# A change to a kernel

A Trainium2 kernel in raw Bass. Each change is traced through the code before it is run; then its result is given, and at the end why.

## The inputs

From the reference program:

~~~python
kernel_name = 'mk_sandwich_d2_jaxref_r4_b7c72c'
~~~

The reference program's inputs, by name, type and shape:

~~~text
L0_attn_x: float32 [8, 512, 512]
L0_ffn_factors: float32 [8, 512, 512]
L0_ffn_bias: float32 [512]
L1_attn_norm_scale: float32 [512]
L1_attn_split_scale: float32 [512]
L1_attn_Wq: float32 [512, 512]
L1_attn_Wk: float32 [128, 512]
L1_attn_Wv: float32 [128, 512]
L1_attn_Wo: float32 [512, 512]
L1_ffn_gate_w: float32 [1408, 512]
L1_ffn_up_w: float32 [1408, 512]
L1_ffn_down_w: float32 [512, 1408]
L1_ffn_gate_s: float32 [1408]
L1_ffn_up_s: float32 [1408]
L1_ffn_down_s: float32 [512]
~~~

## The kernel

This version passes the check below. Parts that the changes do not touch are left out, as marked.

~~~python
from contextlib import ExitStack
import concourse.bass as bass
from concourse import mybir
P = 128
B = 8
N = 512
T = N // P
HEADS = 8
GROUPS = 2
DH = 64
HPG = HEADS // GROUPS
INTER = 1408
IT = INTER // P
RANK = 8
EPS = 1e-5
# ... lines 16 to 26 left out
def rows_of(dram, b):
    if isinstance(b, int):
        return dram[b, :, :].rearrange("(t p) n -> p t n", p=P)
    return dram[bass.ds(b, 1), :, :].rearrange("a (t p) n -> p (a t) n", p=P)
def blocks_of(row):
    return row.rearrange("p (t c) -> p t c", t=T)
def products(nc, out, pairs):
    for n, (lhsT, rhs) in enumerate(pairs):
        last = nc.tensor.matmul(out, lhsT, rhs, start=(n == 0), stop=(n == len(pairs) - 1))
# ... lines 36 to 56 left out
def row_scales(nc, s, pool, mv, ve, rs, shift, exponent, step, at):
    nc.gpsimd.tensor_scalar(ve, mv[:, :, 1], EPS, None, ALU.add)
    nc.gpsimd.tensor_scalar(shift, mv[:, :, 0], -1.0, None, ALU.mult).then_inc(step, 1)
    pool.wait_ge(step, at + 1)
    nc.gpsimd.tensor_tensor(rs, ve, exponent, ALU.pow).then_inc(step, 1)
    pool.wait_ge(step, at + 2)
    return nc.gpsimd.tensor_tensor(shift, shift, rs, ALU.mult)
def column_attention(nc, s, x_in, factors):
    with ExitStack() as ctx:
        def sb(name, shape, dt=F32):
            return ctx.enter_context(nc.sbuf_tensor(name, shape, dt))
        def sem(name):
            return s.stack.enter_context(nc.semaphore("a0_" + name))
# ... lines 70 to 76 left out
        prob = sb("prob", [P, T, N])
# ... lines 78 to 80 left out
        mv = sb("mv", [P, T, 2])
        ve = sb("ve", [P, T])
        rs = sb("rs", [P, T])
        shift = sb("shift", [P, T])
# ... lines 85 to 95 left out
        x_loaded = [sem("x_loaded0"), sem("x_loaded1")]
        factor_loaded, factor_used = sem("factor_loaded"), sem("factor_used")
        own_bn, stats = sem("own_bn"), sem("stats")
        pool_step, scales = sem("pool_step"), sem("scales")
# ... lines 100 to 108 left out
        def _(sp):
            def load_x(b, p):
                dst = s.x[:, b * T:(b + 1) * T, :] if isinstance(b, int) else s.x[:, bass.ds(b * T, T), :]
# ... lines 112 to 125 left out
        def _(pool):
# ... lines 127 to 131 left out
            def lo_of(b, p, t):
                pool.wait_ge(xh_ready, b * T + t + 1)
                nc.gpsimd.tensor_tensor(xl[:, p, t, :], xn[:, p, t, :], xh[:, p, t, :].bitcast(F32),
                                        ALU.subtract).then_inc(xl_ready, 1)
# ... lines 136 to 143 left out
            def add(b, t):
# ... lines 145 to 168 left out
        def _(act):
            act.sem_inc(ctx_normed, T)
            def exp(b, p, t):
# ... lines 172 to 174 left out
                nc.scalar.activation(prob[:, t, :], score[t % 2][:, :], ACT.Exp,
                                     bias=neg_max[:, p * T + t:p * T + t + 1], scale=1.0,
                                     accum_out=row_sum[:, p * T + t:p * T + t + 1]).then_inc(exp_ready, 1)
            def hi_of(b, p, g, first):
# ... lines 179 to 181 left out
                dst = (xth if g < T else pth)[:, p, :, (g % T) * P:(g % T + 1) * P]
                nc.scalar.copy(dst, blocks_of(turned[g % 2][:, :])).then_inc(hi_ready, 1)
            def norm(b, t):
# ... lines 185 to 187 left out
                nc.scalar.activation(normed[:, t % 2, :], context[t][:, :], ACT.Identity,
                                     bias=oshift[:, t:t + 1], scale=ors[:, t:t + 1]).then_inc(ctx_normed, 1)
# ... lines 190 to 202 left out
        def _(dve):
# ... lines 204 to 213 left out
            def normalised(b, p, tiles):
                if tiles[0] == 0:
                    dve.wait_ge(scales, b + 1)
                for t in tiles:
                    nc.vector.tensor_scalar(xn[:, p, t, :], tile_of(s.x, b * T + t), mv[:, t, 0:1],
                                            rs[:, t:t + 1], ALU.subtract, ALU.mult).then_inc(xn_ready, 1)
# ... lines 220 to 231 left out
            def lo_of(b, p, g):
                dve.wait_ge(hi_ready, b * 8 + g + 1)
                at = slice((g % T) * P, (g % T + 1) * P)
                hi, lo = ((xth, xtl) if g < T else (pth, ptl))
                nc.vector.tensor_tensor(lo[:, p, :, at], blocks_of(turned[g % 2][:, :]),
                                        hi[:, p, :, at].bitcast(F32), ALU.subtract).then_inc(lo_ready, 1)
# ... lines 238 to 249 left out
            def body(b, p, first, last):
                for t in range(T):
# ... lines 252 to 259 left out
                    if t == 1 and not first:
                        dve.wait_ge(factor_loaded, b * 16 + 16)
                        dve.wait_ge(factor_used, b)
                        nc.vector.tensor_tensor(s.factor_sum[:, :, :], s.factor_sum[:, :, :], factor[:, :, :],
                                                ALU.add).then_inc(factor_used, 1)
# ... lines 265 to 276 left out
        def _(pe):
# ... lines 278 to 287 left out
            def turn(b, p, g, first):
# ... lines 289 to 294 left out
                for k in range(T):
                    at = slice(k * P, (k + 1) * P)
                    src = xn[:, p, g, at] if g < T else prob[:, g - T, at]
# ... lines 298 to 314 left out
                        contexts(b - 1, 1 - p, t)
                    turn(b, p, T + t, first)
# ... lines 317 to 323 stand in the diff
        def sem(name):
            return s.stack.enter_context(nc.semaphore("f0_" + name))
        mh = sb("mh", [P, T, N], F32R)
        ml = sb("ml", [P, T, N], F32R)
# ... lines 328 to 334 left out
        mv = sb("mv2", [P, T, 2])
        ve = sb("ve2", [P, T])
        rs = sb("rs2", [P, T])
        shift = sb("shift2", [P, T])
# ... lines 339 to 343 left out
        turned = [ctx.enter_context(nc.psum_tensor(f"turned2_{i}", [P, N], F32)) for i in range(2)]
        mix = [ctx.enter_context(nc.psum_tensor(f"mix{i}", [P, N], F32)) for i in range(T)]
        bias_loaded, weights = sem("bias_loaded"), sem("weights")
        own_bn, stats = sem("own_bn"), sem("stats")
        pool_step, scales = sem("pool_step"), sem("scales")
        xn_ready, turn_ready, hi_ready, lo_ready = (
            sem("xn_ready"), sem("turn_ready"), sem("hi_ready"), sem("lo_ready"))
        mix_ready, mixed_ready, own_obn, ostats, opool, oscales = (
            sem("mix_ready"), sem("mixed_ready"), sem("own_obn"), sem("ostats"), sem("opool"), sem("oscales"))
        normed_ready, added = sem("normed_ready"), sem("added")
        stored = sem("stored")
        block = ctx.enter_context(nc.Block())
# ... lines 356 to 365 stand in the diff
        def _(pool):
            pool.sem_inc(added, 2)
            def scales_of(b):
                if not (isinstance(b, int) and b == 0):
                    pool.wait_ge(xn_ready, b * T)
                wait_alone(pool, s, stats, b + 1)
                row_scales(nc, s, pool, mv, ve[:, :], rs[:, :], shift[:, :], s.minus_half[:, :],
                           pool_step, b * 2).then_inc(scales, 1)
            def output_scales(b):
                wait_alone(pool, s, ostats, b + 1)
                row_scales(nc, s, pool, omv, ove[:, :], ors[:, :], oshift[:, :], s.minus_half[:, :],
                           opool, b * 2).then_inc(oscales, 1)
            def add(b, t):
                pool.wait_ge(normed_ready, b * T + t + 1 + T)
                x = tile_of(s.x, b * T + t)
                nc.gpsimd.tensor_tensor(x, x, normed[:, t % 2, :], ALU.add).then_inc(added, 1)
# ... lines 382 to 398 left out
        def _(act):
            act.sem_inc(normed_ready, T)
            def normalised(b, p):
# ... lines 402 to 404 left out
                for t in range(T):
                    nc.scalar.activation(xn[:, p, t, :], tile_of(s.x, b * T + t), ACT.Identity,
                                         bias=shift[:, t:t + 1], scale=rs[:, t:t + 1]).then_inc(xn_ready, 1)
            def hi_of(b, p, t, first):
# ... lines 409 to 411 left out
                nc.scalar.copy(xth[:, p, :, t * P:(t + 1) * P],
                               blocks_of(turned[t % 2][:, :])).then_inc(hi_ready, 1)
            def norm(b, t):
                if t == 0:
                    act.wait_ge(oscales, b + 1)
# ... lines 417 to 429 stand in the diff
            for b in (B - 2, B - 1):
                for t in range(T):
                    norm(b, t)
        @block.vector
        def _(dve):
# ... lines 435 to 447 left out
            def lo_of(b, p, t):
                dve.wait_ge(hi_ready, b * T + t + 1)
                at = slice(t * P, (t + 1) * P)
                nc.vector.tensor_tensor(xtl[:, p, :, at], blocks_of(turned[t % 2][:, :]),
                                        xth[:, p, :, at].bitcast(F32), ALU.subtract).then_inc(lo_ready, 1)
            def mixed_of(b, t):
# ... lines 454 to 457 left out
                nc.vector.scalar_tensor_tensor(out=mixed[:, t, :], in0=mix[t][:, :], scalar=RANK ** -0.5,
                                               in1=bias_rows[:, :], op0=ALU.mult, op1=ALU.add).then_inc(mixed_ready, 1)
# ... lines 460 to 468 left out
                last.then_inc(ostats, 1)
            dve.sem_inc(mixed_ready, T)
# ... lines 471 to 479 stand in the diff
                    if t < 2 and not last:
                        tile_stats(b + 1, 2 * t)
                        tile_stats(b + 1, 2 * t + 1)
                        if t == 1:
                            stats_of(b + 1)
# ... lines 485 to 490 stand in the diff
            for t in range(T):
                mixed_of(B - 1, t)
# ... lines 493 to 495 left out
        def _(pe):
# ... lines 497 to 504 left out
            def mixes(b, p, t):
                if t == 0:
                    pe.wait_ge(weights, 2)
# ... lines 508 to 510 left out
                products(nc, mix[t][:, :],
                         [(l[:, p, k, at], r[:, k, :])
                          for k in range(T) for l, r in ((xth, mh), (xtl, mh), (xth, ml))]).then_inc(mix_ready, 1)
# ... lines 514 to 522 left out
def prepare(nc, s):
    s.identity = s.stack.enter_context(nc.sbuf_tensor("identity", [P, P], F32))
    s.minus_half = s.stack.enter_context(nc.sbuf_tensor("minus_half", [P, T], F32))
    s.minus_one = s.stack.enter_context(nc.sbuf_tensor("minus_one", [P, T], F32))
    s.eps_rms = s.stack.enter_context(nc.sbuf_tensor("eps_rms", [P, T], F32))
    s.plus_half = s.stack.enter_context(nc.sbuf_tensor("plus_half", [P, T], F32))
    s.waits_passed = s.stack.enter_context(nc.semaphore("waits_passed"))
    zeroed = s.stack.enter_context(nc.semaphore("identity_zeroed"))
# ... lines 531 to 542 left out
UNITS = HEADS * T
# ... lines 544 to 546 left out
NAMES = ["q1", "q2", "q3", "h0", "h1", "wo0", "wo1", "h2", "h3", "wo2", "wo3", "k", "v", "q0"]
SPLIT = [name for name in NAMES if name[0] != "w"]
def side_schedule():
    shares, end = [], {}
    waiting = [(name, {"h": 1, "v": 3 * T * T}.get(name[0], 3 * T)) for name in NAMES]
    at = 0
    for u in range(UNITS):
        shares.append([])
        room = SHARE_BESIDE_OUT if (u - OUT_LAG) % T < 2 else SHARE
        while waiting and room > 0:
            name, count = waiting[0]
# ... lines 558 to 564 stand in the diff
            shares[u].append((name, at, at + step, at + step == count))
            room -= step * cost
            at += step
            if at == count:
                end[name] = u
                waiting.pop(0)
                at = 0
# ... lines 572 to 579 stand in the diff
AHEAD = sum(name[0] in "hkv" or name == "q0" for name in NAMES)
WO = [END[f"wo{t}"] for t in range(T)]
# ... lines 582 to 599 left out
    return [name for name in NAMES if END[name] + lag == u and side_runs(name, first, last, drain)]
def side_runs(name, first, last, drain):
# ... lines 602 to 608 stand in the diff
        def sem(name):
            return s.stack.enter_context(nc.semaphore("a1_" + name))
        def bank(name):
            return ctx.enter_context(nc.psum_tensor("g_" + name, [P, N], F32))
        KV = GROUPS * DH
        wqh, wql = sb("wqh", [P, T, N], F32R), sb("wql", [P, T, N], F32R)
# ... lines 615 to 639 stand in the diff
        neg_max, row_sum, inv_sum = sb("neg_max", [P, 4]), sb("row_sum", [P, 4]), sb("inv_sum", [P, 4])
        score = [bank("score0"), bank("score1")]
# ... lines 642 to 653 stand in the diff
        turn_ready, hi_ready, lo_ready = sem("turn_ready"), sem("hi_ready"), sem("lo_ready")
        out_ready, part_ready, sum_ready = sem("out_ready"), sem("part_ready"), sem("sum_ready")
# ... lines 656 to 659 left out
        block = ctx.enter_context(nc.Block())
        def is_first(b):
# ... lines 662 to 674 stand in the diff
            def body(b, p, first, last):
                if not last:
                    if not first:
                        sp.wait_ge(h_ready, b * T)
                        sp.wait_ge(x_loaded[1 - p], (b + 1 - (1 - p)) * 8)
                    sp.dma_start(x[:, 1 - p, :, :], rows_of(x_in, b + 1)).then_inc(x_loaded[1 - p], 16)
# ... lines 681 to 686 stand in the diff
            sp.wait_ge(stored, B * 16)
            sp.dma_start(res[:, :, :], rows_of(x_in, B - 1)).then_inc(res_loaded, 16)
            store(B - 1)
            sp.wait_ge(stored, B * 16 + 16)
        @block.gpsimd
        def _(pool):
# ... lines 693 to 699 stand in the diff
                        pool.wait_ge(kept_ready, b)
# ... lines 701 to 728 stand in the diff
                at = u % 4
                nc.gpsimd.tensor_scalar(prob[:, at, :], prob[:, at, :], inv_sum[:, at:at + 1],
                                        1.0, ALU.mult, ALU.mult).then_inc(prob_ready, 1)
            def lo_of_output(b, m):
                pool.wait_ge(oh_ready, b * T + m + 1)
                nc.gpsimd.tensor_tensor(ol[:, m, :], out_sum[:, m, :], oh[:, m, :].bitcast(F32),
                                        ALU.subtract).then_inc(ol_ready, 1)
            def residual(b, p, t):
# ... lines 737 to 739 left out
                wait_alone(pool, s, kept_ready, b + 1)
                nc.gpsimd.tensor_scalar(xn[:, t % 2, :], res[:, t, :], kept[:, p, 0, t:t + 1],
                                        kept[:, p, 1, t:t + 1], ALU.mult, ALU.add).then_inc(xn_ready, 1)
            def output_scales(b):
                wait_alone(pool, s, ostats, b + 1)
                row_scales(nc, s, pool, omv, ove[:, :], ors[:, :], oshift[:, :], s.minus_half[:, :],
                           opool, b * 2).then_inc(oscales, 1)
            def add(b, t):
# ... lines 748 to 754 stand in the diff
                if u > 0 or not first:
                    if not drain or u == 0:
                        normalise(b * UNITS + u - 1, u + 3)
                for m, at in enumerate(CONVERT):
                    if at + 1 == u and not drain:
                        lo_of_output(b, m)
                    if at + 1 - UNITS == u and not first:
# ... lines 762 to 766 left out
                if u in ADD and not first:
                    add(b - 1, ADD.index(u))
# ... lines 769 to 780 left out
        def _(act):
            def h_of(b, p, t):
                if t == 0:
                    act.wait_ge(scales, b + 1)
                nc.scalar.activation(h[:, t % 2, :], x[:, p, t, :], ACT.Identity, bias=hshift[:, t:t + 1],
                                     scale=hs[:, t:t + 1]).then_inc(h_ready, 1)
            def hi_of(b, p, name):
                act.wait_ge(side_ready, side_use(b, name) + 1)
                src = side[side_at(name)]
# ... lines 790 to 800 left out
                else:
                    last = nc.scalar.copy(v[:, 1 - p, :, :, 0:DH],
                                          src[:, :].rearrange("p (t g d) -> p t g d", t=T, g=GROUPS))
                last.then_inc(side_hi, 1)
            def exp(g, u, first):
# ... lines 806 to 809 left out
                nc.scalar.activation(prob[:, at, :], score[u % 2][:, :], ACT.Exp, bias=neg_max[:, at:at + 1],
                                     scale=1.0, accum_out=row_sum[:, at:at + 1]).then_inc(exp_ready, 1)
            def v_lo_of(head, hd):
                act.wait_ge(out_ready, head + 1)
                nc.scalar.copy(v_lo_part[:, hd % 2, :], output[hd % 2][HALF[1], :]).then_inc(part_ready, 1)
            def norm(b, t):
                if t == 0:
# ... lines 817 to 833 stand in the diff
                g = b * UNITS + u
                turn_u = u - TURN_LAG
                if not (first and turn_u < 0) and not (drain and turn_u >= 0):
# ... lines 837 to 840 left out
                    nc.scalar.copy(pth[:, (turn_u // T) % 2, :, at * P:(at + 1) * P],
                                   blocks_of(turned[turn_u % 2][:, :])).then_inc(hi_ready, 1)
# ... lines 843 to 852 left out
                if u in H and not last and not drain:
# ... lines 854 to 861 left out
        def _(dve):
            def stats_of(b, p, t):
                if t == 0:
                    dve.wait_ge(x_loaded[p], (b - p) * 8 + 16)
# ... lines 866 to 876 left out
            def lo_of(b, p, name):
                dve.wait_ge(side_hi, side_split(b, name))
                src = side[side_at(name)]
                if name[0] == "h":
                    cols = slice(int(name[1]) * P, (int(name[1]) + 1) * P)
                    last = nc.vector.tensor_tensor(htl[:, :, cols], blocks_of(src[:, :]),
                                                   hth[:, :, cols].bitcast(F32), ALU.subtract)
                elif name[0] == "q":
                    m = int(name[1])
                    for e, half in enumerate(HALF):
                        last = nc.vector.tensor_tensor(q[HALF[1 - e], 2 * m + e, :], src[half, :],
                                                       q[half, 2 * m + e, :].bitcast(F32), ALU.subtract)
                elif name == "k":
                    for g in range(GROUPS):
                        for half in HALF:
                            last = nc.vector.tensor_tensor(kl[half, 1 - p, g, :], src[HALF[g], :],
                                                           kh[HALF[g], 1 - p, g, :].bitcast(F32), ALU.subtract)
                else:
                    last = nc.vector.tensor_tensor(v[:, 1 - p, :, :, DH:],
                                                   src[:, :].rearrange("p (t g d) -> p t g d", t=T, g=GROUPS),
                                                   v[:, 1 - p, :, :, 0:DH].bitcast(F32), ALU.subtract)
                last.then_inc(side_free, 1)
            def total_of(b, use, t):
# ... lines 900 to 902 left out
                nc.vector.tensor_tensor(total[:, t, :], side[side_at(f"wo{t}")][:, :], xn[:, t % 2, :],
                                        ALU.add).then_inc(total_ready, 1)
                dve.wait_ge(total_ready, b * T + t + 1 + 2)
                nc.vector.bn_stats(obn[:, t, :], total[:, t, :]).then_inc(side_free, 1)
# ... lines 907 to 911 left out
            def sum_of(b, hd):
# ... lines 913 to 916 left out
                nc.vector.tensor_tensor(out_sum[HALF[hd % 2], m % T, :], output[hd % 2][HALF[0], :],
                                        v_lo_part[:, hd % 2, :], ALU.add).then_inc(sum_ready, 1)
            def hi_of_output(b, m):
                dve.wait_ge(sum_ready, b * HEADS + 2 * m + 2)
                nc.vector.tensor_copy(oh[:, m, :], out_sum[:, m, :]).then_inc(oh_ready, 1)
# ... lines 922 to 949 stand in the diff
                    dve.wait_ge(scored, g + 1)
                    at = u % 4
# ... lines 952 to 957 left out
                for name in side_done(u, first, last, drain, 2):
                    if name in SPLIT:
                        lo_of(b, p, name)
                turn_u = u - TURN_LAG
                if not (first and turn_u < 0) and not (drain and turn_u >= 0):
# ... lines 963 to 965 left out
                    nc.vector.tensor_tensor(ptl[:, at, :, cols], blocks_of(turned[turn_u % 2][:, :]),
                                            pth[:, at, :, cols].bitcast(F32), ALU.subtract).then_inc(lo_ready, 1)
# ... lines 968 to 989 left out
        def _(pe):
# ... lines 991 to 993 left out
            def turn_h(b, use, t):
                side_bank(use)
                pe.wait_ge(h_ready, b * T + t + 1)
# ... lines 997 to 1002 left out
            def side_share(b, name, start, end, done):
# ... lines 1004 to 1008 left out
                if name == "k" and start == 0:
                    pe.wait_ge(side_free, side_use(b, "h3") + 1)
                if name == "wo0" and start == 0:
                    pe.wait_ge(ol_ready, (b + 1) * T)
                for m in range(start, end):
                    k, n, bank_cols = m // 3 % T, m % 3, slice(0, N)
                    if name == "v":
                        cols = bank_cols = slice(m // (3 * T) * P, (m // (3 * T) + 1) * P)
                        pairs = split(hth[:, k, cols], htl[:, k, cols], wvh[:, k, :], wvl[:, k, :])
                    elif name == "k":
                        pairs = split(wkh[:, k, :], wkl[:, k, :], hth[:, k, :], htl[:, k, :])
                    else:
                        cols = slice(int(name[-1]) * P, (int(name[-1]) + 1) * P)
                        pairs = (split(wqh[:, k, cols], wql[:, k, cols], hth[:, k, :], htl[:, k, :])
                                 if name[0] == "q" else
                                 split(oh[:, k, cols], ol[:, k, cols], woh[:, k, :], wol[:, k, :]))
                    last = nc.tensor.matmul(out[:, bank_cols], *pairs[n], start=(k == 0 and n == 0),
                                            stop=(k == T - 1 and n == 2))
                if done:
# ... lines 1028 to 1035 stand in the diff
                turn_u = u - TURN_LAG
                if not (first and turn_u < 0) and not (drain and turn_u >= 0):
# ... lines 1038 to 1040 left out
                    for k in range(T):
                        cols = slice(k * P, (k + 1) * P)
                        mm = nc.tensor.transpose(turned[turn_u % 2][:, cols], prob[:, turn_u % 4, cols],
# ... lines 1044 to 1071 left out
                for name, start, end, done in side_works(u, first, last, drain):
                    side_share(b, name, start, end, done)
            def body(b, p, first, last):
                for u in range(UNITS):
# ... lines 1076 to 1079 left out
INNER_PAIRS = IT + T // 2
def turn_bank(p, t):
# ... lines 1082 to 1087 stand in the diff
            return ctx.enter_context(nc.sbuf_tensor("f_" + name, shape, dt))
        def sem(name):
            return s.stack.enter_context(nc.semaphore("f1_" + name))
        def bank(name):
            return ctx.enter_context(nc.psum_tensor("f_" + name, [P, N], F32))
# ... lines 1093 to 1099 stand in the diff
        hidden = sb("hidden", [P, 2, N])
        hh, hl = sb("hh", [P, 2, N], F32R), sb("hl", [P, 2, N], F32R)
        y = sb("y", [P, T, N])
        lo_max, lo_column, lo_row = sb("lo_max", [P, IT]), sb("lo_column", [P, 1]), sb("lo_row", [1, P])
        lo_most, lo_counts = sb("lo_most", [1, 1]), sb("lo_counts", [1, 1], I32)
        bn, mv = sb("bn", [P, T, 6]), sb("mv", [P, T, 2])
        ve, rs, shift = sb("ve", [P, T]), sb("rs", [P, T]), sb("shift", [P, T])
        obn, omv = sb("obn", [P, T, 6]), sb("omv", [P, T, 2])
# ... lines 1108 to 1117 stand in the diff
            sem("gate_ready"), sem("up_ready"), sem("silu_ready"), sem("hidden_ready"))
        hh_ready, hl_ready, down_used = sem("hh_ready"), sem("hl_ready"), sem("down_used")
# ... lines 1120 to 1123 left out
        block = ctx.enter_context(nc.Block())
        def is_first(b):
# ... lines 1126 to 1136 stand in the diff
                    sp.dma_start(raw[i % 2][:, j, :], src[i, :, :]).then_inc(raw_loaded[i % 2], 16)
            sp.wait_ge(wl_ready, IT)
            sp.dma_start(x[:, 1, :, :], rows_of(x_in, 1)).then_inc(x_loaded[1], 16)
            sp.wait_ge(lo_step, 2)
            sp.dma_start(lo_row[:, :], lo_column[:, :]).then_inc(lo_turned, 16)
            def store(b, p):
                sp.wait_ge(added, (b + 2) * T)
                sp.dma_start(rows_of(out, b), x[:, p, :, :]).then_inc(stored, 16)
            def body(b, p, first, last):
                if not first:
                    store(b - 1, 1 - p)
                if not last and not first:
                    sp.wait_ge(stored, b * 16)
                    sp.dma_start(x[:, 1 - p, :, :], rows_of(x_in, b + 1)).then_inc(x_loaded[1 - p], 16)
            over_batches(sp, body)
            store(B - 1, (B - 1) % 2)
            sp.wait_ge(stored, B * 16)
        @block.gpsimd
        def _(pool):
            def scales_of(b):
# ... lines 1157 to 1159 left out
                row_scales(nc, s, pool, mv, ve[:, :], rs[:, :], shift[:, :], s.minus_half[:, :],
                           pool_step, b * 2).then_inc(scales, 1)
            def lo_of_hidden(b, i, at):
                pool.wait_ge(hh_ready, b * IT + i + 1)
                nc.gpsimd.tensor_tensor(hl[:, at, :], hidden[:, at, :], hh[:, at, :].bitcast(F32),
                                        ALU.subtract).then_inc(hl_ready, 1)
# ... lines 1166 to 1169 left out
            def add(b, p, t):
                pool.wait_ge(normed, b * T + t + 1)
                nc.gpsimd.tensor_tensor(x[:, p, t, :], x[:, p, t, :], y[:, t, :], ALU.add).then_inc(added, 1)
# ... lines 1173 to 1191 left out
        def _(act):
            def normalised(b, p):
# ... lines 1194 to 1196 left out
                for t in range(T):
                    nc.scalar.activation(xn[:, t, :], x[:, p, t, :], ACT.Identity, bias=shift[:, t:t + 1],
                                         scale=rs[:, t:t + 1]).then_inc(xn_ready, 1)
            def hi_of_xt(b, t, bank_of):
                if t == 0 and not is_first(b):
                    act.wait_ge(up_ready, b * IT)
                act.wait_ge(turn_ready, b * T + t + 1)
                nc.scalar.copy(xth[:, :, t * P:(t + 1) * P],
                               blocks_of(inner[bank_of(t)][:, :])).then_inc(th_ready, 1)
            def silu_of(b, p, i, first):
                act.wait_ge(gate_ready, b * IT + i + 1)
                if not (first and i < 2):
                    act.wait_ge(hidden_ready, b * IT + i - 1)
# ... lines 1210 to 1221 left out
            def body(b, p, first, last):
                for i in range(IT):
                    if first:
                        act.wait_ge(raw_loaded[i % 2], (i // 2 + 1) * 48)
                        nc.scalar.copy(wh[:, i, :, :], raw[i % 2]).then_inc(wh_ready, 1)
# ... lines 1227 to 1237 left out
        def _(dve):
# ... lines 1239 to 1286 left out
            def body(b, p, first, last):
                for i in range(IT):
                    if first:
                        dve.wait_ge(wh_ready, i + 1)
                        nc.vector.tensor_tensor(wl[:, i, :, :], raw[i % 2], wh[:, i, :, :].bitcast(F32),
                                                ALU.subtract).then_inc(wl_ready, 1)
# ... lines 1293 to 1322 left out
        def _(pe):
            def turn(b, p, t):
                pe.wait_ge(xn_ready, b * T + t + 1)
                if not is_first(b):
                    pe.wait_ge(hidden_ready, b * IT - 1 + t // 2)
# ... lines 1328 to 1331 left out
            def inner_of(b, p, i, first, with_lo):
# ... lines 1333 to 1336 left out
                if i >= 2:
                    pe.wait_ge(hidden_ready, b * IT + i - 1)
# ... lines 1339 to 1346 left out
            def down_of(b, p, i, first, with_lo):
                pe.wait_ge(hl_ready, b * IT + i + 1)
# ... lines 1349 to 1382 left out
def four_blocks(nc, x_in, factors, bias, norm_scale, split_scale, wq_t, wk_t, wv_t, wo_t,
                gate_t, up_t, down_t, gate_s, up_s, down_s, out):
    x_mixed = nc.dram_tensor("x_mixed", [B, N, N], F32).ap()
    x_attended = nc.dram_tensor("x_attended", [B, N, N], F32).ap()
    with ExitStack() as stack:
# ... lines 1388 to 1399 stand in the diff
           L1_ffn_gate_w, L1_ffn_up_w, L1_ffn_down_w, L1_ffn_gate_s, L1_ffn_up_s, L1_ffn_down_s):
    import numpy as np
# ... lines 1402 to 1405 left out
    def inner_tiles(w):
        return w.reshape(IT, P, T, P).transpose(0, 3, 2, 1).reshape(IT, P, N)
    arrays = {
        "x": L0_attn_x, "factors": L0_ffn_factors, "bias": L0_ffn_bias,
        "norm_scale": per_partition(L1_attn_norm_scale), "split_scale": per_partition(L1_attn_split_scale),
        "wq_t": L1_attn_Wq.T, "wk_t": L1_attn_Wk.T, "wv_t": L1_attn_Wv.T, "wo_t": L1_attn_Wo.T,
        "gate_t": inner_tiles(L1_ffn_gate_w), "up_t": inner_tiles(L1_ffn_up_w),
# ... lines 1413 to 1422 left out
~~~

## The check

Each version is built for the chip and then run in the instruction-level simulator with its race detector on. The run must end, and the outputs must be finite and agree with the reference within bounds. A version can fail by a data race, a semaphore race, a deadlock, NaN or inf, wrong values, a read of memory that it has not written, or a refusal by the build. The simulator fills memory that was never written with NaN and refuses most reads of bytes that still belong to an earlier tile.

## Change 1, to the kernel above

~~~diff
--- before.py
+++ after.py
@@ -317,7 +317,7 @@
             over_batches(pe, body)
             for t in range(T):
                 contexts(B - 1, (B - 1) % 2, t)
-def linear_map(nc, s, bias, x_out):
+def linear_map(nc, s, bias, x_out, fetch):
     with ExitStack() as ctx:
         def sb(name, shape, dt=F32):
             return ctx.enter_context(nc.sbuf_tensor(name, shape, dt))
@@ -356,10 +356,14 @@
         @block.sync
         def _(sp):
             sp.dma_start(bias_rows[:, :], bias.partition_broadcast(P)).then_inc(bias_loaded, 16)
+            fetch(sp, "start")
             def store(b, p, first, last):
                 sp.wait_ge(added, (b + 1) * T + 2)
                 src = s.x[:, b * T:(b + 1) * T, :] if isinstance(b, int) else s.x[:, bass.ds(b * T, T), :]
                 sp.dma_start(rows_of(x_out, b), src).then_inc(stored, 16)
+                if last:
+                    sp.wait_ge(stored, 16)
+                    fetch(sp, "stored")
             over_batches(sp, store)
             sp.wait_ge(stored, B * 16)
         @block.gpsimd
@@ -417,13 +421,14 @@
                 act.wait_ge(added, b * T + t + 1)
                 nc.scalar.activation(normed[:, t % 2, :], mixed[:, t, :], ACT.Identity,
                                      bias=oshift[:, t:t + 1], scale=ors[:, t:t + 1]).then_inc(normed_ready, 1)
-            nc.scalar.copy(mh[:, :, :], s.factor_sum[:, :, :]).then_inc(weights, 1)
             normalised(0, 0)
             def body(b, p, before, last):
                 for t in range(T):
                     hi_of(b, p, t, before == 0)
                     if before == 2:
                         norm(b - 2, t)
+                if before == 0:
+                    nc.scalar.copy(mh[:, :, :], s.factor_sum[:, :, :]).then_inc(weights, 1)
                 if not last:
                     normalised(b + 1, 1 - p)
             over_batches_two_behind(act, body)
@@ -471,9 +476,6 @@
             for t in range(T):
                 tile_stats(0, t)
             stats_of(0)
-            dve.wait_ge(weights, 1)
-            nc.vector.tensor_tensor(ml[:, :, :], s.factor_sum[:, :, :], mh[:, :, :].bitcast(F32),
-                                    ALU.subtract).then_inc(weights, 1)
             def body(b, p, first, last):
                 for t in range(T):
                     lo_of(b, p, t)
@@ -485,6 +487,10 @@
                     if not first:
                         mixed_of(b - 1, t)
                         tile_output_stats(b - 1, t)
+                if first:
+                    dve.wait_ge(weights, 1)
+                    nc.vector.tensor_tensor(ml[:, :, :], s.factor_sum[:, :, :], mh[:, :, :].bitcast(F32),
+                                            ALU.subtract).then_inc(weights, 1)
                 if not first:
                     output_stats(b - 1)
             over_batches(dve, body)
@@ -558,7 +564,7 @@
             cost = {"h": 2, "v": 0.5}.get(name[0], 1)
             i = NAMES.index(name)
             before = [end[n] + (2 if n[0] == "w" else 3) for n in NAMES[i - 2:i - 1] if n in end]
-            before += {"wo0": [CONVERT[-1] - UNITS + 2], "k": [end.get("h3", 0) + 3], "h0": [H[0] + 1], "h1": [H[1] + 1]}.get(name, [])
+            before += {"wo0": [CONVERT[-1] - UNITS + 2], "k": [end.get("h3", 0) + 3], "h0": [H[0] + 2], "h1": [H[1] + 2]}.get(name, [])
             if at == 0 and before and max(before) > u:
                 break
             step = min(count - at, max(1, int(room / cost)))
@@ -572,8 +578,8 @@
     assert not waiting
     return shares, end
 STATS = (0, 1, 2, 2)
-SCALES = (3, 4, 5)
-H = (6, 7, 10, 11)
+SCALES = (3, 4)
+H = (5, 6, 10, 11)
 SHARE, SHARE_BESIDE_OUT = 8, 4
 CONVERT = (20, 24, 32, 40)
 SHARES, END = side_schedule()
@@ -602,7 +608,26 @@
     if name[0] == "w":
         return not first
     return not drain and (not last or name in ("q1", "q2", "q3"))
-def grouped_attention(nc, s, norm_scale, split_scale, wq_t, wk_t, wv_t, wo_t, x_in, x_out):
+def attention_fetch(nc, s, stack, norm_scale, split_scale, wq_t, wk_t, wv_t, wo_t, x_in):
+    def sb(name, shape):
+        return stack.enter_context(nc.sbuf_tensor("g_" + name, shape, F32, side="right"))
+    s.prob = sb("prob", [P, T, N])
+    s.total = sb("total", [P, T, N])
+    s.out_sum = sb("out_sum", [P, T, N])
+    s.feature = sb("feature", [P, 3, T])
+    s.w_loaded = s.stack.enter_context(nc.semaphore("a1_w_loaded"))
+    s.x_first_loaded = s.stack.enter_context(nc.semaphore("a1_x_first_loaded"))
+    def fetch(sp, when):
+        if when == "start":
+            for dst, src in ((s.prob[:, :, :], wq_t), (s.total[:, :, :], wo_t),
+                             (blocks_of(s.out_sum[:, 0, :]), wk_t), (blocks_of(s.out_sum[:, 1, :]), wv_t)):
+                sp.dma_start(dst, src.rearrange("(k p) n -> p k n", p=P)).then_inc(s.w_loaded, 16)
+            for dst, src in ((s.feature[:, 0, :], norm_scale), (s.feature[:, 1, :], split_scale)):
+                sp.dma_start(dst, src).then_inc(s.w_loaded, 16)
+        else:
+            sp.dma_start(s.x_pair[:, 0, :, :], rows_of(x_in, 0)).then_inc(s.x_first_loaded, 16)
+    return fetch
+def grouped_attention(nc, s, x_in, x_out, fetch):
     with ExitStack() as ctx:
         def sb(name, shape, dt=F32):
             return ctx.enter_context(nc.sbuf_tensor("g_" + name, shape, dt))
@@ -615,25 +640,22 @@
         wkh, wkl = sb("wkh", [P, T, KV], F32R), sb("wkl", [P, T, KV], F32R)
         wvh, wvl = sb("wvh", [P, T, KV], F32R), sb("wvl", [P, T, KV], F32R)
         woh, wol = sb("woh", [P, T, N], F32R), sb("wol", [P, T, N], F32R)
-        feature = sb("feature", [P, 3, T])
-        x = sb("x", [P, 2, T, N])
+        x, prob, total, out_sum, feature = s.x_pair, s.prob, s.total, s.out_sum, s.feature
         res = sb("res", [P, T, N])
         h = sb("h", [P, 2, N])
         hth, htl = sb("hth", [P, T, N], F32R), sb("htl", [P, T, N], F32R)
         q = sb("q", [P, HEADS, N], F32R)
         kh, kl = sb("kh", [P, 2, GROUPS, N], F32R), sb("kl", [P, 2, GROUPS, N], F32R)
         v = sb("v", [P, 2, T, GROUPS, 2 * DH], F32R)
-        prob = sb("prob", [P, T, N])
         pth, ptl = sb("pth", [P, 2, T, N], F32R), sb("ptl", [P, 2, T, N], F32R)
         v_lo_part = sb("v_lo_part", [DH, 2, N])
-        out_sum = sb("out_sum", [P, T, N])
         oh, ol = sb("oh", [P, T, N], F32R), sb("ol", [P, T, N], F32R)
         xn = sb("xn", [P, 2, N])
-        total = sb("total", [P, T, N])
         bn, mv = sb("bn", [P, T, 6]), sb("mv", [P, T, 2])
-        ve, rs, shift = sb("ve", [P, T]), sb("rs", [P, T]), sb("shift", [P, T])
+        var, power, exponents = sb("var", [P, 2, T]), sb("power", [P, 2, T]), sb("exponents", [P, 2, T])
+        shift = sb("shift", [P, T])
         kept = sb("kept", [P, 2, 2, T])
-        root, rms, inv_rms = sb("root", [P, T]), sb("rms", [P, T]), sb("inv_rms", [P, T])
+        rms, inv_rms = sb("rms", [P, T]), sb("inv_rms", [P, T])
         hs, hshift = sb("hs", [P, T]), sb("hshift", [P, T])
         obn, omv = sb("obn", [P, T, 6]), sb("omv", [P, T, 2])
         ove, ors, oshift = sb("ove", [P, T]), sb("ors", [P, T]), sb("oshift", [P, T])
@@ -642,12 +664,12 @@
         turned = [bank("turned0"), bank("turned1")]
         output = [bank("output0"), bank("output1")]
         side = [bank("side0"), bank("side1")]
-        w_loaded, scaled, w_ready = sem("w_loaded"), sem("scaled"), sem("w_ready")
+        scaled, w_hi, w_lo = sem("scaled"), sem("w_hi"), sem("w_lo")
         scaled_step = sem("scaled_step")
-        x_loaded = [sem("x_loaded0"), sem("x_loaded1")]
+        x_loaded = [s.x_first_loaded, sem("x_loaded1")]
         res_loaded, stored = sem("res_loaded"), sem("stored")
         own_bn, stats, pool_step, scales = sem("own_bn"), sem("stats"), sem("pool_step"), sem("scales")
-        h_ready, kept_ready = sem("h_ready"), sem("kept_ready")
+        h_ready, kept_ready, exponents_set = sem("h_ready"), sem("kept_ready"), sem("exponents_set")
         side_ready, side_hi, side_free = sem("side_ready"), sem("side_hi"), sem("side_free")
         scored, max_ready, exp_ready = sem("scored"), sem("max_ready"), sem("exp_ready")
         inv_ready, prob_ready = sem("inv_ready"), sem("prob_ready")
@@ -662,13 +684,6 @@
             return isinstance(b, int) and b == 0
         @block.sync
         def _(sp):
-            sp.dma_start(x[:, 0, :, :], rows_of(x_in, 0)).then_inc(x_loaded[0], 16)
-            for dst, src in ((prob[:, :, :], wq_t.rearrange("(k p) n -> p k n", p=P)),
-                             (total[:, :, :], wo_t.rearrange("(k p) n -> p k n", p=P)),
-                             (out_sum[:, 0, :].rearrange("p (k n) -> p k n", k=T), wk_t.rearrange("(k p) n -> p k n", p=P)),
-                             (out_sum[:, 1, :].rearrange("p (k n) -> p k n", k=T), wv_t.rearrange("(k p) n -> p k n", p=P)),
-                             (feature[:, 0, :], norm_scale), (feature[:, 1, :], split_scale)):
-                sp.dma_start(dst, src).then_inc(w_loaded, 16)
             def store(b):
                 sp.wait_ge(added, (b + 2) * T)
                 sp.dma_start(rows_of(x_out, b), res[:, :, :]).then_inc(stored, 16)
@@ -681,6 +696,9 @@
                 if not first:
                     sp.wait_ge(stored, b * 16)
                     sp.dma_start(res[:, :, :], rows_of(x_in, b - 1)).then_inc(res_loaded, 16)
+                    if last:
+                        sp.wait_ge(h_ready, B * T)
+                        fetch(sp)
                     store(b - 1)
             sp.sem_inc(stored, 16)
             over_batches(sp, body)
@@ -693,7 +711,7 @@
             pool.sem_inc(added, T)
             pool.sem_inc(ol_ready, T)
             def scales_of(b, p, part):
-                at = b * 7
+                at = b * 6
                 if part == 0:
                     if not is_first(b):
                         pool.wait_ge(h_ready, b * T)
@@ -701,28 +719,30 @@
                         if not isinstance(b, int):
                             pool.sem_inc(s.waits_passed, 1)
                     wait_alone(pool, s, stats, b + 1)
-                    row_scales(nc, s, pool, mv, ve[:, :], rs[:, :], shift[:, :], s.minus_half[:, :],
-                               pool_step, at)
+                    nc.gpsimd.tensor_scalar(var[:, 0, :], mv[:, :, 1], EPS, None, ALU.add)
+                    nc.gpsimd.tensor_copy(var[:, 1, :], mv[:, :, 1])
+                    nc.gpsimd.tensor_scalar(shift[:, :], mv[:, :, 0], -1.0, None, ALU.mult).then_inc(pool_step, 1)
+                    pool.wait_ge(pool_step, at + 1)
+                    nc.gpsimd.tensor_tensor(power[:, :, :], var[:, :, :], exponents[:, :, :],
+                                            ALU.pow).then_inc(pool_step, 1)
+                    pool.wait_ge(pool_step, at + 2)
+                    nc.gpsimd.tensor_tensor(shift[:, :], shift[:, :], power[:, 0, :], ALU.mult)
                 elif part == 1:
-                    nc.gpsimd.tensor_tensor(root[:, :], mv[:, :, 1], s.plus_half[:, :],
-                                            ALU.pow).then_inc(pool_step, 1)
+                    nc.gpsimd.tensor_tensor(rms[:, :], power[:, 1, :], power[:, 0, :], ALU.mult).then_inc(pool_step, 1)
                     pool.wait_ge(pool_step, at + 3)
-                    nc.gpsimd.tensor_tensor(rms[:, :], root[:, :], rs[:, :], ALU.mult).then_inc(pool_step, 1)
+                    nc.gpsimd.tensor_tensor(rms[:, :], rms[:, :], s.eps_rms[:, :], ALU.add).then_inc(pool_step, 1)
                     pool.wait_ge(pool_step, at + 4)
-                    nc.gpsimd.tensor_tensor(rms[:, :], rms[:, :], s.eps_rms[:, :], ALU.add).then_inc(pool_step, 1)
-                else:
-                    pool.wait_ge(pool_step, at + 5)
                     nc.gpsimd.tensor_tensor(inv_rms[:, :], rms[:, :], s.minus_one[:, :],
                                             ALU.pow).then_inc(pool_step, 1)
-                    pool.wait_ge(pool_step, at + 6)
-                    nc.gpsimd.tensor_tensor(hs[:, :], rs[:, :], inv_rms[:, :], ALU.mult).then_inc(pool_step, 1)
+                    pool.wait_ge(pool_step, at + 5)
+                    nc.gpsimd.tensor_tensor(hs[:, :], power[:, 0, :], inv_rms[:, :], ALU.mult).then_inc(pool_step, 1)
                     nc.gpsimd.tensor_tensor(hshift[:, :], shift[:, :], inv_rms[:, :],
                                             ALU.mult).then_inc(scales, 1)
             def keep_scales(b, p):
                 if not isinstance(b, int) or b > 1:
                     pool.wait_ge(xn_ready, (b - 1) * T)
                 wait_alone(pool, s, scales, b + 1)
-                nc.gpsimd.tensor_copy(kept[:, p, 0, :], rs[:, :])
+                nc.gpsimd.tensor_copy(kept[:, p, 0, :], power[:, 0, :])
                 nc.gpsimd.tensor_copy(kept[:, p, 1, :], shift[:, :]).then_inc(kept_ready, 1)
             def normalise(g, u):
                 wait_alone(pool, s, inv_ready, g + 1)
@@ -748,7 +768,10 @@
                 pool.wait_ge(normed_ready, b * T + t + 1)
                 nc.gpsimd.tensor_tensor(res[:, t, :], res[:, t, :], total[:, t, :],
                                         ALU.add).then_inc(added, 1)
-            for part in range(3):
+            nc.gpsimd.memset(exponents[:, 0, :], -0.5)
+            nc.gpsimd.memset(exponents[:, 1, :], 0.5).then_inc(exponents_set, 1)
+            pool.wait_ge(exponents_set, 1)
+            for part in range(2):
                 scales_of(0, 0, part)
             keep_scales(0, 0)
             def step(b, p, u, first, last, drain):
@@ -817,17 +840,19 @@
                     act.wait_ge(oscales, b + 1)
                 nc.scalar.activation(total[:, t, :], total[:, t, :], ACT.Identity,
                                      bias=oshift[:, t:t + 1], scale=ors[:, t:t + 1]).then_inc(normed_ready, 1)
+            raw_k, raw_v = blocks_of(out_sum[:, 0, :]), blocks_of(out_sum[:, 1, :])
+            act.wait_ge(scaled, 1)
+            nc.scalar.copy(wkh[:, :, :], raw_k)
+            nc.scalar.copy(wvh[:, :, :], raw_v).then_inc(w_hi, 1)
             h_of(0, 0, 0)
             h_of(0, 0, 1)
+            act.wait_ge(scaled, 2)
+            nc.scalar.copy(wqh[:, :, :], prob[:, :, :]).then_inc(w_hi, 1)
             for t in range(T):
                 hi_of(-1, 1, f"h{t}")
                 if t < 2:
                     h_of(0, 0, t + 2)
-            act.wait_ge(scaled, 1)
-            nc.scalar.copy(wkh[:, :, :], out_sum[:, 0, :].rearrange("p (k n) -> p k n", k=T))
-            nc.scalar.copy(wvh[:, :, :], out_sum[:, 1, :].rearrange("p (k n) -> p k n", k=T))
-            nc.scalar.copy(wqh[:, :, :], prob[:, :, :])
-            nc.scalar.copy(woh[:, :, :], total[:, :, :]).then_inc(w_ready, 1)
+            nc.scalar.copy(woh[:, :, :], total[:, :, :]).then_inc(w_hi, 1)
             for name in ("k", "v", "q0"):
                 hi_of(-1, 1, name)
             def step(b, p, u, first, last, drain):
@@ -922,28 +947,33 @@
             dve.sem_inc(total_ready, 2)
             for t in range(T):
                 stats_of(0, 0, t)
-            dve.wait_ge(w_loaded, 6 * 16)
+            dve.wait_ge(s.w_loaded, 6 * 16)
             nc.vector.tensor_tensor(feature[:, 2, :], feature[:, 0, :], feature[:, 1, :],
                                     ALU.mult).then_inc(scaled_step, 1)
             dve.wait_ge(scaled_step, 1)
-            raw_k = out_sum[:, 0, :].rearrange("p (k n) -> p k n", k=T)
-            raw_v = out_sum[:, 1, :].rearrange("p (k n) -> p k n", k=T)
+            raw_k, raw_v = blocks_of(out_sum[:, 0, :]), blocks_of(out_sum[:, 1, :])
             for k in range(T):
-                nc.vector.tensor_scalar(prob[:, k, :], prob[:, k, :], feature[:, 2, k:k + 1], DH ** -0.5,
-                                        ALU.mult, ALU.mult)
                 for w in (raw_k, raw_v):
                     last = nc.vector.tensor_scalar(w[:, k, :], w[:, k, :], feature[:, 2, k:k + 1], None, ALU.mult)
             last.then_inc(scaled, 1)
+            for k in range(T):
+                last = nc.vector.tensor_scalar(prob[:, k, :], prob[:, k, :], feature[:, 2, k:k + 1], DH ** -0.5,
+                                               ALU.mult, ALU.mult)
+            last.then_inc(scaled, 1)
+            dve.wait_ge(w_hi, 1)
+            nc.vector.tensor_tensor(wkl[:, :, :], raw_k, wkh[:, :, :].bitcast(F32), ALU.subtract)
+            nc.vector.tensor_tensor(wvl[:, :, :], raw_v, wvh[:, :, :].bitcast(F32), ALU.subtract).then_inc(w_lo, 1)
             for t in range(T):
                 lo_of(-1, 1, f"h{t}")
-            dve.wait_ge(w_ready, 1)
-            nc.vector.tensor_tensor(wkl[:, :, :], raw_k, wkh[:, :, :].bitcast(F32), ALU.subtract)
-            nc.vector.tensor_tensor(wvl[:, :, :], raw_v, wvh[:, :, :].bitcast(F32), ALU.subtract)
-            nc.vector.tensor_tensor(wql[:, :, :], prob[:, :, :], wqh[:, :, :].bitcast(F32), ALU.subtract)
+            dve.wait_ge(w_hi, 2)
+            nc.vector.tensor_tensor(wql[:, :, :], prob[:, :, :], wqh[:, :, :].bitcast(F32),
+                                    ALU.subtract).then_inc(w_lo, 1)
+            lo_of(-1, 1, "k")
+            dve.wait_ge(w_hi, 3)
             nc.vector.tensor_tensor(wol[:, :, :], total[:, :, :], woh[:, :, :].bitcast(F32),
-                                    ALU.subtract).then_inc(w_ready, 1)
-            for name in ("k", "v", "q0"):
-                lo_of(-1, 1, name)
+                                    ALU.subtract).then_inc(w_lo, 1)
+            lo_of(-1, 1, "v")
+            lo_of(-1, 1, "q0")
             def step(b, p, u, first, last, drain):
                 g = b * UNITS + u
                 if not drain:
@@ -1028,8 +1058,8 @@
                     last.then_inc(side_ready, 1)
             for t in range(T):
                 turn_h(0, t, t)
-            pe.wait_ge(w_ready, 2)
-            for name, count in (("k", 3 * T), ("v", 3 * T * T), ("q0", 3 * T)):
+            for name, count, group in (("k", 3 * T, 1), ("v", 3 * T * T, 1), ("q0", 3 * T, 2)):
+                pe.wait_ge(w_lo, group)
                 side_share(-1, name, 0, count, True)
             def step(b, p, u, first, last, drain):
                 g = b * UNITS + u
@@ -1082,6 +1112,14 @@
     return (p * INNER_PAIRS + t // 2) % 2 * 2 + t % 2
 def pair_at(p, i):
     return (p * INNER_PAIRS + T // 2 + i) % 2 * 2
+def ffn_fetch(nc, s, gate_t, up_t, down_t, x_in):
+    s.ffn_x_loaded = s.stack.enter_context(nc.semaphore("f1_x_first_loaded"))
+    s.ffn_raw_loaded = s.stack.enter_context(nc.semaphore("f1_raw_first_loaded"))
+    def fetch(sp):
+        sp.dma_start(s.x_pair[:, 0, :, :], rows_of(x_in, 0)).then_inc(s.ffn_x_loaded, 16)
+        for j, src in enumerate((gate_t, up_t, down_t)):
+            sp.dma_start(s.x_pair[:, 1, j, :], src[0, :, :]).then_inc(s.ffn_raw_loaded, 16)
+    return fetch
 def gated_ffn(nc, s, gate_t, up_t, down_t, gate_s, up_s, down_s, x_in, out):
     with ExitStack() as ctx:
         def sb(name, shape, dt=F32):
@@ -1093,7 +1131,7 @@
         wh, wl = sb("wh", [P, IT, 3, N], F32R), sb("wl", [P, IT, 3, N], F32R)
         inner_scale = sb("inner_scale", [P, 2, IT])
         down_scale = sb("down_scale", [P, N])
-        x = sb("x", [P, 2, T, N])
+        x = s.x_pair
         xn = sb("xn", [P, T, N])
         xth, xtl = sb("xth", [P, T, N], F32R), sb("xtl", [P, T, N], F32R)
         silu = sb("silu", [P, 2, N])
@@ -1108,10 +1146,10 @@
         ove, ors, oshift = sb("ove", [P, T]), sb("ors", [P, T]), sb("oshift", [P, T])
         inner = [bank(f"inner{i}") for i in range(4)]
         down = [bank(f"down{i}") for i in range(T)]
-        raw = [y[:, 0:3, :], x[:, 1, 0:3, :]]
-        raw_loaded = [sem("raw_loaded0"), sem("raw_loaded1")]
+        raw = [x[:, 1, 0:3, :], y[:, 0:3, :]]
+        raw_loaded = [s.ffn_raw_loaded, sem("raw_loaded1")]
         scale_loaded, wh_ready, wl_ready = sem("scale_loaded"), sem("wh_ready"), sem("wl_ready")
-        x_loaded, stored = [sem("x_loaded0"), sem("x_loaded1")], sem("stored")
+        x_loaded, stored = [s.ffn_x_loaded, sem("x_loaded1")], sem("stored")
         own_bn, stats, pool_step, scales = sem("own_bn"), sem("stats"), sem("pool_step"), sem("scales")
         xn_ready, turn_ready, th_ready, tl_ready = sem("xn_ready"), sem("turn_ready"), sem("th_ready"), sem("tl_ready")
         gate_ready, up_ready, silu_ready, hidden_ready = (
@@ -1126,11 +1164,10 @@
             return isinstance(b, int) and b == 0
         @block.sync
         def _(sp):
-            sp.dma_start(x[:, 0, :, :], rows_of(x_in, 0)).then_inc(x_loaded[0], 16)
             for dst, src in ((inner_scale[:, 0, :], gate_s), (inner_scale[:, 1, :], up_s),
                              (down_scale[:, :], down_s.partition_broadcast(P))):
                 sp.dma_start(dst, src).then_inc(scale_loaded, 16)
-            for i in range(IT):
+            for i in range(1, IT):
                 if i >= 2:
                     sp.wait_ge(wl_ready, i - 1)
                 for j, src in enumerate((gate_t, up_t, down_t)):
@@ -1388,12 +1425,16 @@
         s = Shared()
         s.stack = stack
         prepare(nc, s)
+        started = stack.enter_context(ExitStack())
         with ExitStack() as resident:
             s.x = resident.enter_context(nc.sbuf_tensor("x_resident", [P, B * T, N], F32))
             s.factor_sum = resident.enter_context(nc.sbuf_tensor("factor_sum", [P, T, N], F32))
             column_attention(nc, s, x_in, factors)
-            linear_map(nc, s, bias, x_mixed)
-        grouped_attention(nc, s, norm_scale, split_scale, wq_t, wk_t, wv_t, wo_t, x_mixed, x_attended)
+            s.x_pair = stack.enter_context(nc.sbuf_tensor("x_pair", [P, 2, T, N], F32, side="right"))
+            attention_start = attention_fetch(nc, s, started, norm_scale, split_scale, wq_t, wk_t, wv_t, wo_t, x_mixed)
+            linear_map(nc, s, bias, x_mixed, attention_start)
+        grouped_attention(nc, s, x_mixed, x_attended, ffn_fetch(nc, s, gate_t, up_t, down_t, x_attended))
+        started.close()
         gated_ffn(nc, s, gate_t, up_t, down_t, gate_s, up_s, down_s, x_attended, out)
 def kernel(L0_attn_x, L0_ffn_factors, L0_ffn_bias, L1_attn_norm_scale, L1_attn_split_scale,
            L1_attn_Wq, L1_attn_Wk, L1_attn_Wv, L1_attn_Wo,
~~~

### Trace

1. The hunks in order.
 - linear_map takes `fetch`. SP calls it with "start" after the bias load, and with "stored" behind `sp.wait_ge(stored, 16)` in the last store.
 - The factor split into mh and ml moves behind the first batch's turns (`weights`).
 - `side_schedule`, SCALES (2 parts) and H (5, 6) shift.
 - `attention_fetch` puts prob, total, out_sum and feature on the right side, with `w_loaded` and `x_first_loaded`.
 - grouped_attention uses s.x_pair, var/power/exponents, and w_hi/w_lo in place of w_ready.
 - Its SP calls the FFN fetch in the last body.
 - The Pool scales go from 7 steps to 6.
 - The weight preparation on ACT, DVE and PE is reordered.
 - gated_ffn swaps the raw slots and starts its loop at 1.
 - four_blocks allocates x_pair and `started`.

2. linear_map's SP queue. Each trip runs `sp.wait_ge(added, (b + 1) * T + 2)` and then `sp.dma_start(rows_of(x_out, b), src).then_inc(stored, 16)`. No trip waits on `stored` before the next store. For b=0 the wait is added >= 6, for b=1 >= 10, and for b=7 >= 34. The value of `added` comes from Pool's adds and says nothing about a finished store. So after the b=7 store has been issued, up to eight stores of 16 each may be outstanding on the one semaphore.

3. Then `if last:` runs `sp.wait_ge(stored, 16)` and `fetch(sp, "stored")`, which reads `rows_of(x_in, 0)` of x_mixed, the bytes that store 0 writes. Does stored >= 16 mean store 0 has landed? The total is 128, and 16 can be reached by store 0, by store 1, or by a mixture of engine completions. The Trainium skill's DMA page states that two DMAs in flight sharing a semaphore let a wait pass before the earlier one has landed, because the later one's early completions fill the count. It also says completion is not FIFO per issuing engine. Could another edge order it? The only wait that covers all stores, `sp.wait_ge(stored, B * 16)`, comes after over_batches, hence after the fetch. The suspicion stands: different increments can meet this wait, and the read of x_mixed row 0 is not ordered behind its write.

4. Does the older code ever wait this way? In grouped_attention `sp.wait_ge(stored, b * 16)` follows `sp.sem_inc(stored, 16)`. At b=7 the value 112 equals 16 plus stores 0 to 5, every one issued so far, so the count is complete. In gated_ffn `store(b - 1, ...)` is followed by a wait for b * 16, also every one issued. The new 16 of 128 is different in kind.

5. The FFN fetch in the last attention body. It overwrites x_pair[:,0] and x_pair[:,1,0:3] after `sp.wait_ge(h_ready, B * T)`, that is 32, the last h_of reading batch 7. The statistics reads of x precede scales, which precede h_of. x_attended row 0 was stored by store(0), covered by the 112 of step 4. This one is ordered.

6. gated_ffn. raw[0] is now x[:,1,0:3] and its first 48 arrive on ffn_raw_loaded. The loop from i=1 fills y. At i=2 `wait_ge(wl_ready, 1)` lets raw[0] be refilled, and the count becomes 96 = (2 // 2 + 1) * 48. x[:,1] is reloaded with batch 1 only after `sp.wait_ge(wl_ready, IT)`. The counts agree.

7. w_loaded gets six DMAs and DVE waits for 6 * 16 = 96, all of them, so a mixture cannot matter there. x_first_loaded gets 16 and becomes x_loaded[0], whose first wait is (0 - 0) * 8 + 16 = 16.

8. The factor split: can it deadlock? ACT runs hi_of(0, 0..3), then mh and weights 1. DVE runs lo_of 0..3 and early statistics, then waits for 1 and makes it 2. PE's mixes wait for 2. Printed hi_of and lo_of use nothing from mixes for the first batch. Part of the waits is left out, but no printed line closes a cycle.

9. Pool scales. Per batch: shift 1, power 2, rms 3, rms 4, inv_rms 5, hs 6, so `at = b * 6` agrees. power reads exponents after `exponents_set`, and var before pool_step at+1. hs reads inv_rms after at+5. The operands are all SBUF, which Pool may use. The consumers of SCALES and H in the step are partly left out.

10. Weight preparation. ACT: scaled 1, wkh/wvh, w_hi 1; scaled 2, wqh, w_hi 2; woh, w_hi 3; then the k, v, q0 conversions. DVE: wkl/wvl after 1 gives w_lo 1, wql after 2 gives w_lo 2, wol after 3 gives w_lo 3. PE waits for 1, 1 and 2. DVE's `lo_of(-1, 1, "k")` needs side_hi of k, which ACT gives after woh without waiting for DVE's wol, so no cycle. Who orders wol before PE reads it? The wo0 share waits for ol_ready, which follows oh_ready, which DVE increments long after wol on its in-order queue. That path closes it.

11. Space and lifetime. Through linear_map, x_resident 64 KiB, factor_sum 8, x_pair 16 and the fetched prob, total and out_sum 24 make 112 KiB. The map's own list is partly left out, so its total cannot be formed. The FFN keeps the same x size, now on the right. x_pair is allocated before the `started` tensors, so `started.close()` releases in stack order.

12. Weighing. The certain defect is the partial wait on `stored` with eight stores outstanding. It is met in the second block, ahead of anything later. A detector that checks which increments meet a wait should name it as a semaphore race. The x_mixed row 0 read behind it is the data race that follows. If the simulator takes one queue's DMAs as finishing in order, the change would go through, since nothing else printed fails. The forecast is a semaphore race at `sp.wait_ge(stored, 16)`.

Verdict before the run: it fails with a semaphore race (chance of passing: 20 in 100).

### Result

The version failed with a semaphore race.

~~~text
SemaphoreRace: SP (I-2090) waits for semaphore $148 f0_stored >= 16, which can be met by SP (I-2037) (incremented it to 16) and also by SP (I-2088) (incremented it to 128): on hardware the wait may pass after either.
~~~

## Trying a fix

Step 3 found this fault: the waiter I-2090 is `sp.wait_ge(stored, 16)`. Increments I-2037, reaching 16, and I-2088, reaching 128, can both meet it. The repair needs every issued store counted: eight times 16, or `B * 16`, without another semaphore.

~~~diff
--- before.py
+++ after.py
@@ -363,5 +363,5 @@
                 sp.dma_start(rows_of(x_out, b), src).then_inc(stored, 16)
                 if last:
-                    sp.wait_ge(stored, 16)
+                    sp.wait_ge(stored, B * 16)
                     fetch(sp, "stored")
             over_batches(sp, store)
~~~

The wait now needs all eight stores, 128 in total, so no subset can meet it and `fetch(sp, "stored")` reads row 0 after its write. All eight are issued before it, so it adds no deadlock, and no space or semaphore is added. The fetch stays inside `linear_map`, behind the last store instead of the first. The risk is a second fault in the reordered attention or FFN start, where the printed counts agree but some waits are left out. Chance of passing: 83 in 100.

The patched version passed the check.

The run confirms that no semaphore race or other failure is left under the check; the patched version was not run on a chip. It tests the reordered parts together, so no hunk is proven alone. The patch cures the fault but adds more order than the read of row 0 needs: the fetch waits for all eight stores, so it cannot overlap any of stores 1 to 7 still in flight. Counting every store is not the only repair: by the rule below, a wait for 16 placed before store 1 is issued, or a semaphore of its own for store 0, would also order the read.

## Why change 1 failed

The rule is that a wait for a count proves one store landed only if increments that it does not count are ordered after the wait, or after the increments that it does count. The check's race detector holds a wait to this rule, and stores 1 to 7 meet neither condition: the printed wait before each is on `added`, not on `stored`.

Before the change, the one printed wait on `stored` in linear_map was for the full `B * 16`, ahead of the end of the block, and x_mixed was first read by the next block.

The hazard is real on a chip by the Trainium skill's DMA page: with two DMAs in flight on one semaphore, a later one's early engine completions can fill the count before the earlier has landed, and completion is not FIFO per issuing engine. The fetch could then read stale row 0. Seven batches of work separate the two, so an actual stale read may be rare; not run.

The trace in hindsight. Steps 2 and 3 decided the case. Step 9 has one false phrase, "var before pool_step at+1": the power operation reads `var` after `pool.wait_ge(pool_step, at + 1)`.

The result settles step 12's doubt about DMAs of one queue finishing in order: the check did not take that for ordering. Steps 8, 9 and 11 left parts open on left-out lines; the patched version keeps those changes unaltered and passes. The data race named as following in step 12 is not in the message, and no data race was reported for the patched version.

To carry over. When a prefetch is placed behind a wait for one particular DMA, check that every increment of that semaphore that the count leaves out is ordered after the wait, or after the increments that it counts. If not, wait for the count of all the DMAs issued so far, wait for that DMA before the next one is issued, or give it a semaphore of its own.
